# A change to a kernel

A Trainium2 kernel in raw Bass. Each change is traced through the code before it is run; then its result is given, and at the end why.

## The inputs

From the reference program:

~~~python
kernel_name = 'mk_seq_preln_d1_jaxref_r8_a6e762'
~~~

The reference program's inputs, by name, type and shape:

~~~text
L0_attn_x: float32 [4, 1024, 128]
L0_attn_Wq: float32 [128, 128]
L0_attn_bq: float32 [128]
L0_attn_Wk: float32 [128, 128]
L0_attn_bk: float32 [128]
L0_attn_Wv: float32 [128, 128]
L0_attn_bv: float32 [128]
L0_attn_Wo: float32 [128, 128]
L0_attn_bo: float32 [128]
L0_ffn_ln1_scale: float32 [128]
L0_ffn_ln1_shift: float32 [128]
L0_ffn_wq: float32 [128, 128]
L0_ffn_wk: float32 [128, 128]
L0_ffn_wv: float32 [128, 128]
L0_ffn_wo: float32 [128, 128]
L0_ffn_bo: float32 [128]
L0_ffn_ln2_scale: float32 [128]
L0_ffn_ln2_shift: float32 [128]
L0_ffn_gate_w: float32 [128, 8]
L0_ffn_w1: float32 [8, 128, 256]
L0_ffn_w2: float32 [8, 128, 256]
L0_ffn_w3: float32 [8, 256, 128]
~~~

## The kernel

This version passes the check below. Parts that the changes do not touch are left out, as marked.

~~~python
import concourse.bass as bass
from concourse import mybir
from contextlib import ExitStack
def preln_layer_kernel(nc: bass.Bass, x, Wq, bq, Wk, bk, Wv, bv, Wo, bo,
                       ln1_scale, ln1_shift, wq, wk, wv, wo, fbo,
                       ln2_scale, ln2_shift, gate_w, w1, w2, w3, out):
    fp32 = mybir.dt.float32
    bf16 = mybir.dt.bfloat16
    fp32r = mybir.dt.float32r
    ALU = mybir.AluOpType
    ACT = mybir.ActivationFunctionType
    X = mybir.AxisListType.X
    P = 128
    B, S, D = x.shape
    NT = B * S // P
    H, HD = 16, 8
    EX, HID = w1.shape[0], w1.shape[2]
    EPS = 1e-5
    HG = 4
    NG = B * H // HG
    TB = S // P
    Q = 512
    SCALE = HD ** -0.5
    MASKED = -3.0e38
    KS = 96
    KM = 98
    PARTS = [(0, 0), (0, 1), (0, 2), (1, 0), (1, 1), (2, 0)]
    CH = 2
    NC = NT // CH
    W = CH * P
    def wait_alone(eng, semaphore, count):
        eng.wait_ge(semaphore, count)
        if not isinstance(count, int):
            eng.sem_inc(passed)
    def skewed(eng, fs, order=None, peeled=0):
        order = order or list(reversed(range(len(fs))))
        lag = len(fs) - 1
# ... lines 38 to 42 left out
        for i in range(peeled):
            stages(i)
        with eng.Fori(peeled, NC) as i:
            stages(i)
        for i in range(NC, NC + lag):
            stages(i)
    def first(i, n=1):
        return isinstance(i, int) and i < n
    MAXU = []
    for c in (1, 0):
        for t in range(4 * c, TB):
            w = min(Q, (t + 1) * P - c * Q)
            n = {128: 4, 256: 2}.get(w, 1)
            MAXU += [(t, c, i, n, w) for i in range(0, HG, n)]
    EXPG = []
    for c in (1, 0):
        for j in range(4 * (c + 1)):
            w = (c + 1) * Q - max(c * Q, j * P)
            EXPG.append((c, j, w, j >= 4 * c))
    EXPU = [(n, i, {128: 4, 256: 2}.get(EXPG[n][2], 1)) for n in range(len(EXPG))
            for i in range(0, HG, {128: 4, 256: 2}.get(EXPG[n][2], 1))]
    NMU, NEU, NEG = len(MAXU), len(EXPU), len(EXPG)
    LATE_UNITS = sum(1 for u in EXPU if EXPG[u[0]][0] == 1)
    LATE_KEYS = sum(1 for u in MAXU if u[1] == 1)
    NDG = sum(g[3] for g in EXPG)
    UNITS_UNTIL = [sum(1 for u in EXPU if u[0] <= n) for n in range(NEG)]
    DIAG_UNTIL = [sum(g[3] for g in EXPG[:n + 1]) for n in range(NEG)]
    def since(ring, u):
        before = [v for v in range(u) if ring[v] == ring[u]]
        if before:
            return before[-1] + 1
        return max(v for v in range(len(ring)) if ring[v] == ring[u]) + 1 - len(ring)
    PV_LAG = 2
    MAX_BY = 29
    def turn_order():
        order, m, e = [], 0, 0
        for n in range(NEG):
            if n == PV_LAG:
                order.append(("copy_ctx", 1))
            if n == 8 + PV_LAG:
                order.append(("copy_ctx", 0))
            for u in [u for u in EXPU if u[0] == n]:
                order.append(("exp", e))
                e += 1
                while m < min(NMU, e * NMU // MAX_BY):
                    order.append(("max", m))
                    m += 1
            if m == NMU and ("negate_max", 0) not in order:
                order.append(("negate_max", 0))
                turn_at = n + 1
            order.append(("pv", n - PV_LAG))
            if ("negate_max", 0) in order and n == turn_at:
                order.append(("turn_max", 0))
            if n == PV_LAG + 1:
                order.append(("turn_ctx", 1))
            if n == NEG - 1:
                order.append(("turn_ctx", 0))
        return order
    TURN = turn_order()
    EXPB = [e % 3 for e in range(NEU)]
    MAXB = [m % 3 for m in range(NMU)]
    ctx = ExitStack()
    with ctx:
        def sb(name, shape, dt=fp32):
            return ctx.enter_context(nc.sbuf_tensor(name, shape, dt))
        def sem(name):
            return ctx.enter_context(nc.semaphore(name))
        banks = [ctx.enter_context(nc.psum_tensor(f"bank{i}", [P, Q], fp32)) for i in range(8)]
        qparts = nc.dram_tensor("qparts", (2, B, 3, H // HG, HD, HG * Q), bf16, kind="Internal").ap()
        kparts = nc.dram_tensor("kparts", (2, B, 3, H // HG, HD, HG * Q), bf16, kind="Internal").ap()
# ... lines 113 to 129 left out
        fbo_r = sb("fbo_r", [P, D])
        w1_s = sb("w1_s", [P, EX, HID])
        w2_s = sb("w2_s", [P, EX, HID])
        w3_s = sb("w3_s", [P, EX, HID // P, D])
        gate_s = sb("gate_s", [P, EX])
        ffn_in = sem("ffn_weights_loaded")
        passed = sem("passed")
        w_in = sem("weights_loaded")
        consts = sem("consts_ready")
        with ExitStack() as mix, nc.Block() as block:
            def mb(name, shape, dt=fp32):
                return mix.enter_context(nc.sbuf_tensor(name, shape, dt))
            RING = 4
            st0 = mb("st0", [P, NT, 2])
            ve0 = mb("ve0", [P, NT])
            rs0 = mb("rs0", [P, NT])
            h0 = mb("h0", [P, CH, D])
            h0T = mb("h0T", [P, W])
            sqa = mb("sqa", [P, W])
# ... lines 149 to 163 left out
            bT0, bAB, bV, bC, bO, bT1, bQK, bV2 = banks
            x_in = [sem(f"x_loaded{b}") for b in range(B)]
            names = ["bn0_done", "st0_done", "ve0_done", "rs0_done", "h0_done", "h0_turned", "h0T_done", "ab_done",
                     "vproj_done", "sq_done", "sqsum_done", "vb_done", "eqk_done", "coeff_done", "ov_done",
                     "wo_done", "xbo_done", "x1_done", "bn1_done", "st1_done", "ve1_done", "ve2_done", "rstd1_done",
                     "rr_done", "hh_done", "hh_turned", "hT_done", "qk_done", "v_done", "part1_done",
                     "rest_done", "part2_done", "part3_done", "vs_done", "qparts_stored", "kparts_stored", "order_done"]
            s = {n: sem(n) for n in names}
            @block.sync
            def _(sp):
                xv = x.rearrange("b (t p) d -> b p t d", p=P)
                for b in range(B):
                    sp.dma_start(xs[:, b * TB:(b + 1) * TB, :], xv[b]).then_inc(x_in[b], 16)
                for dst, src in ((Wq_s, Wq), (Wk_s, Wk), (Wv_s, Wv), (Wo_s, Wo),
                                 (wq_s, wq), (wk_s, wk), (wv_s, wv), (wo_s, wo)):
                    sp.dma_start(dst[:, :], src).then_inc(w_in, 16)
                for dst, src in ((bq_c, bq), (bk_c, bk), (bv_c, bv), (s1_c, ln1_scale), (t1_c, ln1_shift),
                                 (s2_c, ln2_scale), (t2_c, ln2_shift)):
                    sp.dma_start(dst, src.rearrange("(p a) -> p a", a=1)).then_inc(w_in, 16)
                for dst, src in ((bo_r, bo), (fbo_r, fbo)):
                    sp.dma_start(dst[:, :], src.partition_broadcast(P)).then_inc(w_in, 16)
                qd = qparts.rearrange("h b a g d (i t) -> h b (g d i) a t", i=HG)
                kd = kparts.rearrange("h b a g d (i t) -> h b (g d i) a t", i=HG)
                HC = Q // W
                def store(i):
                    wait_alone(sp, s["part3_done"], 2 * i + 2)
                    for parts, dst, stored in ((qp, qd, s["qparts_stored"]), (kp, kd, s["kparts_stored"])):
                        if not first(i):
                            wait_alone(sp, stored, 16 * i)
                        sp.dma_start(dst[i // HC % 2, i // (2 * HC), :, :, bass.ds(i % HC * W, W)],
                                     parts[:, i % RING]).then_inc(stored, 16)
                store(0)
                with sp.Fori(1, NC) as i:
                    store(i)
                sp.wait_ge(s["qparts_stored"], 16 * NC)
                sp.wait_ge(s["kparts_stored"], 16 * NC)
            @block.gpsimd
            def _(pool):
                g = nc.gpsimd
                g.memset(power[:, :], -0.5).then_inc(consts, 1)
                g.memset(ident[:, :], 0.0).then_inc(consts, 1)
                g.memset(headones[:, :], 1.0).then_inc(consts, 1)
                g.memset(maskb[:, :], 0.0).then_inc(consts, 1)
                pool.wait_ge(consts, 4)
                g.affine_select(out=ident[:, :], in_=ident[:, :], compare_op=ALU.not_equal, fill=1.0,
                                base=0, pattern=[[-1, P]], channel_multiplier=1).then_inc(consts, 1)
                hv = headones[:, :].rearrange("p (h d) -> p h d", d=HD)
                g.affine_select(out=hv, in_=hv, compare_op=ALU.is_ge, fill=0.0, base=0,
                                pattern=[[-HD, H], [0, HD]], channel_multiplier=1).then_inc(consts, 1)
                g.affine_select(out=maskb[:, :], in_=maskb[:, :], compare_op=ALU.is_ge, fill=MASKED,
                                base=0, pattern=[[-1, P]], channel_multiplier=1).then_inc(consts, 1)
                pool.wait_ge(consts, 7)
                g.affine_select(out=hv, in_=hv, compare_op=ALU.is_ge, fill=0.0, base=HD - 1,
                                pattern=[[HD, H], [0, HD]], channel_multiplier=-1).then_inc(consts, 1)
                g.tensor_copy(identb[:, :], ident[:, :]).then_inc(consts, 1)
                pool.wait_ge(s["ve0_done"], 1)
                g.tensor_tensor(rs0[:, :], ve0[:, :], power[:, :], ALU.pow).then_inc(s["rs0_done"], 1)
                pool.wait_ge(w_in, 16 * 17)
                def add_bias(i):
                    wait_alone(pool, s["h0_done"], CH * (i + 1))
                    xc = xs[:, bass.ds(CH * i, CH), :]
                    g.tensor_tensor(xc, xc, bo_r[:, :].unsqueeze(1).to_broadcast([P, CH, D]), ALU.add)\
                        .then_inc(s["xbo_done"], 1)
                skewed(pool, [None, add_bias, None, None, None, None, None])
                pool.wait_ge(s["ve2_done"], 1)
                g.tensor_tensor(rr[:, :], ve2[:, :], power[:, :], ALU.pow).then_inc(s["rr_done"], 1)
                pool.wait_ge(s["ve1_done"], 1)
                g.tensor_tensor(rstd1[:, :], ve1[:, :], power[:, :], ALU.pow).then_inc(s["rstd1_done"], 1)
                def part3(i):
                    for n, (parts, rest) in enumerate(((qp, qr), (kp, kr))):
                        wait_alone(pool, s["part2_done"], 2 * i + n + 1)
                        g.tensor_tensor(parts[:, i % RING, 2, :], rest[:, i % RING, :], parts[:, i % RING, 1, :],
                                        ALU.subtract).then_inc(s["part3_done"], 1)
                skewed(pool, [None, None, None, None, part3])
            @block.vector
            def _(dve):
                v = nc.vector
                for b in range(B):
                    dve.wait_ge(x_in[b], 16)
                    for t in range(b * TB, (b + 1) * TB):
                        v.bn_stats(bn[:, t, :], xs[:, t, :]).then_inc(s["bn0_done"], 1)
                dve.wait_ge(s["bn0_done"], NT)
                for t in range(NT):
                    v.bn_aggr(st0[:, t, :], bn[:, t, :]).then_inc(s["st0_done"], 1)
                dve.wait_ge(s["st0_done"], NT)
                v.tensor_scalar(ve0[:, :], st0[:, :, 1], EPS, None, ALU.add).then_inc(s["ve0_done"], 1)
                dve.wait_ge(s["rs0_done"], 1)
# ... lines 251 to 308 left out
            def _(act):
                a = nc.scalar
                act.wait_ge(w_in, 16 * 17)
                for dst, src in ((wq_p, wq_s), (wk_p, wk_s)):
                    a.copy(dst[:, :].rearrange("p (g d i) -> p g d i", d=HD, i=HG),
                           src[:, :].rearrange("p (g i d) -> p g d i", d=HD, i=HG)).then_inc(s["order_done"], 1)
                def turned(i):
                    act.wait_ge(s["h0_turned"], i + 1)
# ... lines 317 to 350 left out
            def _(pe):
# ... lines 352 to 354 left out
                pe.wait_ge(s["order_done"], 2)
                def turn(i):
                    pe.wait_ge(s["h0_done"], CH * (i + 1))
                    if not first(i):
                        pe.wait_ge(s["h0T_done"], i)
                    for t in range(CH):
                        last = t_.transpose(bT0[:, t * P:(t + 1) * P], h0[:, t, :], ident[:, :])
                    last.then_inc(s["h0_turned"], 1)
# ... lines 363 to 376 left out
                def mix_out(i):
# ... lines 378 to 383 left out
                    last.then_inc(s["wo_done"], 1)
                skewed(pe, [None, turn, project, None, coeff, mix_out, None])
                def turn2(i):
                    pe.wait_ge(s["hh_done"], CH * (i + 1))
# ... lines 388 to 399 left out
                        pe.wait_ge(s["vs_done"], i)
                    for t in range(CH):
                        last = t_.matmul(bV2[:, t * P:(t + 1) * P], hT[:, t * P:(t + 1) * P], wv_s[:, :],
                                         start=True, stop=True)
                    last.then_inc(s["v_done"], 1)
                skewed(pe, [None, turn2, heads, None, None], [1, 2])
        with ExitStack() as at, nc.Block() as block:
            def ab(name, shape, dt=fp32):
                return at.enter_context(nc.sbuf_tensor(name, shape, dt))
            NS = 2
            qop = [ab(f"qop{i}", [P, 2, HG, Q], bf16) for i in range(NS)]
            kop = [ab(f"kop{i}", [P, 2, HG, Q], bf16) for i in range(NS)]
            vop = [ab(f"vop{i}", [P, TB, HG, 32]) for i in range(NS)]
            NP = 4
            probs = [ab(f"probs{i}", [P, HG, Q]) for i in range(NP)]
            negmax = ab("negmax", [P, 2, HG, TB // 2])
            negmax1 = ab("negmax1", [P, HG, TB // 2])
            negparts = ab("negparts", [P, 2, 2, HG, TB // 2], bf16)
            negrows = ab("negrows", [2 * HG * TB, P], bf16)
            ctxT = ab("ctxT", [P, Q])
            recip = ab("recip", [P, 4, HG])
            centred = ab("centred", [P, CH, D])
            scaled = ab("scaled", [P, CH, D])
            expb, maxb, pvb, miscb = banks[0:3], banks[3:6], banks[6], banks[7]
            late_in = [sem(f"late_operands_loaded{i}") for i in range(NS)]
            early_in = [sem(f"early_operands_loaded{i}") for i in range(NS)]
            rows_in = [sem(f"maxrows_loaded{i}") for i in range(NS)]
            names = ["operands_cleared", "operands_ones", "st_done", "exp_done", "select_done", "vop_ready", "pv_done",
                     "ctx_out", "ctx_turned", "recip_done", "ctx_done", "max_done", "maxred_done", "negmax_done",
                     "neghi_done", "neglo_done", "neg_turned", "neg_out", "residual_step"]
            s = {n: sem(n) for n in names}
            CLEARS = 2 * NS
            def turns(eng, body):
                body(0, 0, 0)
                with eng.Fori(0, NG // 2 - 1) as p:
                    body(2 * p + 1, p, 1)
                    body(2 * p + 2, p + 1, 0)
                body(NG - 1, NG // 2 - 1, 1)
            def is_first(g):
                return isinstance(g, int) and g == 0
            def is_last(g):
                return isinstance(g, int) and g == NG - 1
            def nxt(g, k, par):
                return g + 1, (k if par < NS - 1 else k + 1), (par + 1) % NS
            @block.sync
            def _(sp):
                def load(g, par, half):
                    loaded = (late_in if half else early_in)[par]
                    row = 0
                    for part, times in ((0, 3), (1, 2), (2, 1)):
                        dst = [op[par][row:row + times * HD, half].rearrange("p i t -> p (i t)") for op in (qop, kop)]
                        sp.dma_start(dst[0], qparts[half, g // 4, part, g % 4].unsqueeze(0)
                                     .to_broadcast([times, HD, HG * Q])).then_inc(loaded, 16)
                        sp.dma_start(dst[1], kparts[half, g // 4, 0:times, g % 4]).then_inc(loaded, 16)
                        row += times * HD
                def max_rows(g, k, par):
                    sp.wait_ge(s["neg_out"], g + 1)
                    sp.dma_start(qop[par][KS:KM].rearrange("p h i q -> p (h i q)"), negrows[:, :])\
                        .then_inc(rows_in[par], 16)
                sp.wait_ge(s["operands_cleared"], CLEARS)
                for g in range(NS):
                    load(g, g, 1)
                    load(g, g, 0)
                max_rows(0, 0, 0)
                sp.dma_start(gate_s[:, :], gate_w).then_inc(ffn_in, 16)
                sp.dma_start(w1_s[:, :, :], w1.rearrange("e d h -> d e h")).then_inc(ffn_in, 16)
                sp.dma_start(w2_s[:, :, :], w2.rearrange("e d h -> d e h")).then_inc(ffn_in, 16)
                for k in range(HID // P):
                    sp.dma_start(w3_s[:, :, k, :], w3[:, k * P:(k + 1) * P, :].rearrange("e h d -> h e d"))\
                        .then_inc(ffn_in, 16)
                def turn(g, k, par):
                    more = not (isinstance(g, int) and g + 2 >= NG)
                    if more:
                        wait_alone(sp, s["st_done"], NEU * g + LATE_UNITS)
                        load(g + 2, par, 1)
                    if not is_last(g):
                        max_rows(*nxt(g, k, par))
                    if more:
                        wait_alone(sp, s["st_done"], NEU * (g + 1))
                        load(g + 2, par, 0)
                turn(0, 0, 0)
                with sp.Fori(0, NG // 2 - 2) as p:
                    turn(2 * p + 1, p, 1)
                    turn(2 * p + 2, p + 1, 0)
                for g in range(NG - 3, NG):
                    turn(g, g // 2, g % 2)
            @block.gpsimd
            def _(pool):
                g_ = nc.gpsimd
                for i in range(NS):
                    g_.memset(qop[i][:, :, :, :], 0.0).then_inc(s["operands_cleared"], 1)
                    g_.memset(vop[i][:, :, :, :], 0.0).then_inc(s["operands_ones"], 1)
                pool.wait_ge(s["operands_cleared"], CLEARS)
                pool.wait_ge(s["operands_ones"], NS)
                for i in range(NS):
                    g_.memset(kop[i][KS:KM, :, :, :], 1.0).then_inc(s["operands_ones"], 1)
                wait_alone(pool, s["operands_ones"], 2 * NS)
                for i in range(NS):
                    g_.memset(vop[i][:, :, :, HD:HD + 1], 1.0).then_inc(s["operands_ones"], 1)
                def vcopy(g, k, par):
                    if not (isinstance(g, int) and g < 2):
                        wait_alone(pool, s["pv_done"], NEG * (g - 1))
                    src = vs[:, bass.ds((g // 4) * TB, TB), bass.ds((g % 4) * HG * HD, HG * HD)]
                    g_.tensor_copy(vop[par][:, :, :, 0:HD], src.rearrange("p t (i d) -> p t i d", d=HD))\
                        .then_inc(s["vop_ready"], 1)
                wait_alone(pool, s["operands_ones"], 3 * NS)
                vcopy(0, 0, 0)
                def residual(g, step):
                    xc, yc = (a[:, bass.ds(CH * g, CH), :] for a in (xs, yb))
                    mean = stats1[:, bass.ds(CH * g, CH), 0:1].to_broadcast([P, CH, D])
                    rstd = rstd1[:, bass.ds(CH * g, CH)].unsqueeze(2).to_broadcast([P, CH, D])
                    bias = fbo_r[:, :].unsqueeze(1).to_broadcast([P, CH, D])
                    out, a, b, op = ((centred[:, :, :], xc, mean, ALU.subtract),
                                     (scaled[:, :, :], centred[:, :, :], rstd, ALU.mult),
                                     (yc, scaled[:, :, :], bias, ALU.add),
                                     (xc, xc, yc, ALU.add))[step]
                    if not (is_first(g) and step == 0):
                        wait_alone(pool, s["residual_step"], 4 * g + step)
                    g_.tensor_tensor(out, a, b, op).then_inc(s["residual_step"], 1)
                def turn(g, k, par):
                    for n in range(NEG):
                        if n < 4:
                            residual(g, n)
                        if EXPG[n][3]:
                            wait_alone(pool, s["exp_done"], NEU * g + UNITS_UNTIL[n])
                            d = probs[n % NP][:, :, 0:P]
                            g_.affine_select(out=d, in_=d, compare_op=ALU.is_ge, fill=0.0, base=0,
                                             pattern=[[0, HG], [1, P]], channel_multiplier=-1)\
                                .then_inc(s["select_done"], 1)
                        if n == 6 and not is_last(g):
                            vcopy(*nxt(g, k, par))
                turns(pool, turn)
            @block.vector
            def _(dve):
                v = nc.vector
                for i in range(NS):
                    v.memset(kop[i][:, :, :, :], 0.0).then_inc(s["operands_cleared"], 1)
                def max_unit(g, m):
                    t, c, i, n, w = MAXU[m]
                    dve.wait_ge(s["max_done"], NMU * g + m + 1)
                    dst = negmax[:, t // 4, i:i + n, t % 4:t % 4 + 1] if c == 0 else negmax1[:, i:i + n, t - 4:t - 3]
                    src = maxb[MAXB[m]][:, 0:n * w].rearrange("p (i k) -> p i k", i=n)
                    v.tensor_reduce(dst, src, X, ALU.max, negate=True).then_inc(s["maxred_done"], 1)
                def row_max(g):
                    dve.wait_ge(s["maxred_done"], NMU * (g + 1))
                    late = negmax[:, 1, :, :]
                    v.tensor_tensor(late, late, negmax1[:, :, :], ALU.min).then_inc(s["negmax_done"], 1)
                    dve.wait_ge(s["negmax_done"], g + 1)
                    if not is_first(g):
                        dve.wait_ge(s["neg_turned"], g)
                    v.tensor_copy(negparts[:, 0], negmax[:, :, :, :]).then_inc(s["neghi_done"], 1)
                    dve.wait_ge(s["neghi_done"], g + 1)
                    v.tensor_tensor(negparts[:, 1], negmax[:, :, :, :], negparts[:, 0], ALU.subtract)\
                        .then_inc(s["neglo_done"], 1)
                def max_rows_out(g):
                    dve.wait_ge(s["neg_turned"], g + 1)
                    if not is_first(g):
                        dve.wait_ge(*rows_before(g))
                    v.tensor_copy(negrows[:, :], miscb[0:2 * HG * TB, 0:P // 2].bitcast(bf16))\
                        .then_inc(s["neg_out"], 1)
                par_of = {}
                def rows_before(g):
                    par, k = par_of["now"]
                    return rows_in[(par - 1) % NS], 16 * (k if par == 0 else k + 1)
                def normalize(g, half):
                    dve.wait_ge(s["ctx_turned"], 2 * g + half + 1)
                    cv = miscb[:, :].rearrange("p (t i c) -> p t i c", t=4, i=HG)
                    v.reciprocal(recip[:, :, :], cv[:, :, :, HD]).then_inc(s["recip_done"], 1)
                    dve.wait_ge(s["recip_done"], 2 * g + half + 1)
                    first_tile = (g // 4) * TB + (4 if half == 0 else 0)
                    dst = att[:, bass.ds(first_tile, 4), bass.ds((g % 4) * HG * HD, HG * HD)]
                    v.tensor_tensor(dst.rearrange("p t (i d) -> p t i d", d=HD), cv[:, :, :, 0:HD],
                                    recip[:, :, :].unsqueeze(3).to_broadcast([P, 4, HG, HD]), ALU.mult)\
                        .then_inc(s["ctx_done"], 1)
                par_of["now"] = (0, 0)
                for m in range(NMU):
                    max_unit(0, m)
                row_max(0)
                max_rows_out(0)
                def turn(g, k, par):
                    for what, m in TURN:
                        if what == "max" and not is_last(g):
                            max_unit(g + 1, m)
                        if what == "negate_max" and not is_last(g):
                            row_max(g + 1)
                        if what == "turn_max" and not is_last(g):
                            g1, k1, par1 = nxt(g, k, par)
                            par_of["now"] = (par1, k1)
                            max_rows_out(g1)
                        if what == "turn_ctx" and m == 1 and not is_first(g):
                            normalize(g - 1, 1)
                        if what == "turn_ctx" and m == 0:
                            normalize(g, 0)
                turns(dve, turn)
                normalize(NG - 1, 1)
            @block.scalar
            def _(act):
                a = nc.scalar
                def exp_unit(g, e):
                    n, i, heads = EXPU[e]
                    w = EXPG[n][2]
                    if i == 0 and not (is_first(g) and n < NP):
                        act.wait_ge(s["pv_done"], NEG * g + n - NP + 1)
                    act.wait_ge(s["st_done"], NEU * g + e + 1)
                    a.activation(probs[n % NP][:, i:i + heads, 0:w],
                                 expb[EXPB[e]][:, 0:heads * w].rearrange("p (i q) -> p i q", i=heads),
                                 ACT.Exp, scale=SCALE).then_inc(s["exp_done"], 1)
                def ctx_copy(g, half):
                    act.wait_ge(s["pv_done"], NEG * g + (8 if half == 0 else 12))
                    if not (is_first(g) and half == 0):
                        act.wait_ge(s["ctx_turned"], 2 * g + half)
                    a.copy(ctxT[:, :], pvb[:, :]).then_inc(s["ctx_out"], 1)
                def turn(g, k, par):
                    for what, m in TURN:
                        if what == "exp":
                            exp_unit(g, m)
                        if what == "copy_ctx" and m == 1 and not is_first(g):
                            ctx_copy(g - 1, 1)
                        if what == "copy_ctx" and m == 0:
                            ctx_copy(g, 0)
                turns(act, turn)
                ctx_copy(NG - 1, 1)
            @block.tensor
            def _(pe):
                t_ = nc.tensor
                def max_unit(g, k, par, m):
                    t, c, i, n, w = MAXU[m]
                    if m == 0:
                        pe.wait_ge(late_in[par], LOADS * (k + 1))
                    if m == LATE_KEYS:
                        pe.wait_ge(early_in[par], LOADS * (k + 1))
                    if not (is_first(g) and m < 3):
                        pe.wait_ge(s["maxred_done"], NMU * g + since(MAXB, m))
                    diag = c == 1 or t < 4
                    for h in range(n):
                        o = maxb[MAXB[m]][:, h * w:(h + 1) * w]
                        last = t_.matmul(o, qop[par][0:KS, t // 4, i + h, t % 4 * P:(t % 4 + 1) * P],
                                         kop[par][0:KS, c, i + h, 0:w], start=True, stop=not diag)
                        if diag:
                            last = t_.matmul(o[:, w - P:w], identb[:, :], maskb[:, :], start=False, stop=True)
                    last.then_inc(s["max_done"], 1)
                def st_unit(g, par, e):
                    n, i, heads = EXPU[e]
                    c, j, w, _ = EXPG[n]
                    if not (is_first(g) and e < 3):
                        pe.wait_ge(s["exp_done"], NEU * g + since(EXPB, e))
                    for h in range(heads):
                        last = t_.matmul(expb[EXPB[e]][:, h * w:(h + 1) * w],
                                         kop[par][0:KM, j // 4, i + h, j % 4 * P:(j % 4 + 1) * P],
                                         qop[par][0:KM, c, i + h, Q - w:Q], start=True, stop=True)
                    last.then_inc(s["st_done"], 1)
                def pv_group(g, par, n):
                    c, j, w, diag = EXPG[n]
                    if n == 0:
                        pe.wait_ge(s["vop_ready"], g + 1)
                        if not is_first(g):
                            pe.wait_ge(s["ctx_out"], 2 * g)
                    if n == 8:
                        pe.wait_ge(s["ctx_out"], 2 * g + 1)
                    pe.wait_ge(s["exp_done"], NEU * g + UNITS_UNTIL[n])
                    if diag:
                        pe.wait_ge(s["select_done"], NDG * g + DIAG_UNTIL[n])
                    for i in range(HG):
                        last = t_.matmul(pvb[32 * i:32 * i + 32, Q - w:Q], vop[par][:, j, i, :],
                                         probs[n % NP][:, i, 0:w], start=j == 0, stop=j == 4 * c + 3)
                    last.then_inc(s["pv_done"], 1)
                def turn_ctx(g, half):
                    pe.wait_ge(s["ctx_out"], 2 * g + half + 1)
                    if half == 1:
                        pe.wait_ge(s["ctx_done"], 2 * g + 1)
                    elif is_last(g):
                        pe.wait_ge(s["ctx_done"], 2 * g)
                    else:
# ... lines 673 to 676 left out
                def turn_max(g):
                    wait_alone(pe, s["neglo_done"], g + 1)
                    if isinstance(g, int) and g == 1:
                        pe.wait_ge(s["neg_out"], 1)
                    elif not is_first(g):
                        wait_alone(pe, s["ctx_done"], 2 * g - 2)
                    t_.transpose(miscb[0:2 * HG * TB, 0:P // 2].bitcast(bf16),
                                 negparts[:, :, :, :, :].rearrange("p a h i t -> p (a h i t)"), identb[:, :])\
                        .then_inc(s["neg_turned"], 1)
                LOADS = 2 * 3 * 16
                pe.wait_ge(s["operands_ones"], 3 * NS)
                for m in range(NMU):
                    max_unit(0, 0, 0, m)
                turn_max(0)
                def turn(g, k, par):
                    g1, k1, par1 = nxt(g, k, par)
                    pe.wait_ge(rows_in[par], 16 * (k + 1))
                    for what, m in TURN:
                        if what == "exp":
                            st_unit(g, par, m)
                        if what == "max" and not is_last(g):
                            max_unit(g1, k1, par1, m)
                        if what == "pv" and m >= 0:
                            pv_group(g, par, m)
                        if what == "pv" and m < 0 and not is_first(g):
                            pv_group(g - 1, (par - 1) % NS, NEG + m)
                        if what == "turn_ctx" and m == 1 and not is_first(g):
                            turn_ctx(g - 1, 1)
                        if what == "turn_ctx" and m == 0:
                            turn_ctx(g, 0)
                        if what == "turn_max" and not is_last(g):
                            turn_max(g1)
                turns(pe, turn)
                for n in range(NEG - PV_LAG, NEG):
                    pv_group(NG - 1, (NG - 1) % NS, n)
                turn_ctx(NG - 1, 1)
        h2_head = sb("h2_head", [P, NT * P])
        h2_rest = sb("h2_rest", [P, NT * P])
        logits = sb("logits", [P, NT, EX])
        w1_head = sb("w1_head", [P, EX, HID])
        w2_head = sb("w2_head", [P, EX, HID])
        w1_rest = sb("w1_rest", [P, EX, HID])
        w2_rest = sb("w2_rest", [P, EX, HID])
        wts = sb("wts", [P, NT, EX])
        with ExitStack() as fi, nc.Block() as block:
            def fb(name, shape, dt=fp32):
                return fi.enter_context(nc.sbuf_tensor(name, shape, dt))
# ... lines 724 to 746 left out
            @block.gpsimd
            def _(pool):
                g = nc.gpsimd
                for e in range(EX):
                    last = g.memset(rank[:, e:e + 1], float(EX - e))
                last.then_inc(s["rank_done"], 1)
                pool.wait_ge(s["vez_done"], 1)
                g.tensor_tensor(rstd2[:, :], vez[:, :], power[:, :], ALU.pow).then_inc(s["rstd2_done"], 1)
            @block.vector
# ... lines 756 to 801 left out
                def wide(a):
                    return a.unsqueeze(2).to_broadcast([P, NT, EX])
# ... lines 804 to 826 left out
            def _(act):
                a = nc.scalar
                def att_fetch(i):
                    if not first(i):
                        act.wait_ge(s["att_turned"], i)
                    a.copy(attc[:, :, :], att[:, bass.ds(CH * i, CH), :]).then_inc(s["attc_done"], 1)
                def att_copy(i):
                    act.wait_ge(s["att_turned"], i + 1)
                    if not first(i):
                        act.wait_ge(s["wo2_done"], i)
                    a.copy(attT[:, :], bA[:, 0:W]).then_inc(s["attT_done"], 1)
                act.wait_ge(ffn_in, 16 * 5)
                for w, head in ((w1_s, w1_head), (w2_s, w2_head)):
                    a.copy(head[:, :, :].bitcast(fp32r), w[:, :, :]).then_inc(s["w_head_done"], 1)
                skewed(act, [att_fetch, att_copy, None, None])
                def scale_shift(i):
                    act.wait_ge(s["hz_turned"], i + 1)
                    if not first(i):
                        act.wait_ge(s["gate_done"], i)
                        act.wait_ge(s["h2T_done"], i)
                    a.activation(hzT[:, :], bH[:, 0:W], ACT.Identity, bias=t2_c, scale=s2_c).then_inc(s["hzT_done"], 1)
                skewed(act, [None, scale_shift, None])
                act.wait_ge(s["gap_done"], 1)
                a.activation(egap[:, :], gap[:, :], ACT.Exp).then_inc(s["egap_done"], 1)
            @block.tensor
            def _(pe):
                t_ = nc.tensor
                def att_turn(i):
                    pe.wait_ge(s["attc_done"], i + 1)
                    if not first(i):
                        pe.wait_ge(s["attT_done"], i)
                    for t in range(CH):
                        last = t_.transpose(bA[:, t * P:(t + 1) * P], attc[:, t, :], ident[:, :])
                    last.then_inc(s["att_turned"], 1)
                def att_out(i):
                    pe.wait_ge(s["attT_done"], i + 1)
                    if not first(i):
                        pe.wait_ge(s["z_done"], i)
                        pe.wait_ge(s["resid_done"], i)
                    for t in range(CH):
                        last = t_.matmul(bZ[:, t * P:(t + 1) * P], attT[:, t * P:(t + 1) * P], wo_s[:, :],
                                         start=True, stop=True)
                    last.then_inc(s["wo2_done"], 1)
                skewed(pe, [None, att_turn, att_out, None])
                pe.wait_ge(ffn_in, 16 * 5)
                def z_turn(i):
                    pe.wait_ge(s["hz_done"], CH * (i + 1))
                    if not first(i):
                        pe.wait_ge(s["hzT_done"], i)
                    for t in range(CH):
                        last = t_.transpose(bH[:, t * P:(t + 1) * P], hz[:, t, :], ident[:, :])
                    last.then_inc(s["hz_turned"], 1)
                def gate(i):
                    pe.wait_ge(s["hzT_done"], i + 1)
                    if not first(i):
                        pe.wait_ge(s["logits_done"], i)
                    for t in range(CH):
                        last = t_.matmul(bG[:, t * EX:(t + 1) * EX], hzT[:, t * P:(t + 1) * P], gate_s[:, :],
                                         start=True, stop=True)
                    last.then_inc(s["gate_done"], 1)
                skewed(pe, [None, z_turn, gate])
        with ExitStack() as ff, nc.Block() as block:
            def eb(name, shape, dt=fp32):
                return ff.enter_context(nc.sbuf_tensor(name, shape, dt))
            NCH = NT * P // Q
            TQ = Q // P
            KH = HID // P
            NU = EX * KH
# ... lines 895 to 901 left out
            UPB = [u % 3 for u in range(NU - 1)] + [1]
            names = ["up_done", "silu_done", "hid_done", "down_done", "acc_done", "chunk_ready", "out_stored"]
            s = {n: sem(n) for n in names}
            def is_first(c):
                return isinstance(c, int) and c == 0
            @block.sync
            def _(sp):
                ov = out.rearrange("b s d -> (b s) d").rearrange("(c t p) d -> c p t d", p=P, t=TQ)
                with sp.Fori(0, NCH) as c:
                    sp.wait_ge(s["acc_done"], EX * TQ * (c + 1))
                    sp.dma_start(ov[c], outb[:, :, :]).then_inc(s["out_stored"], 16)
                sp.wait_ge(s["out_stored"], 16 * NCH)
            @block.gpsimd
            def _(pool):
                g = nc.gpsimd
                def chunk(c):
                    if not is_first(c):
                        wait_alone(pool, s["acc_done"], EX * TQ * c)
                    g.tensor_copy(wc[:, :, :], wts[:, bass.ds(c * TQ, TQ), :]).then_inc(s["chunk_ready"], 1)
                    g.tensor_copy(base[:, :, :], xs[:, bass.ds(c * TQ, TQ), :]).then_inc(s["chunk_ready"], 1)
                chunk(0)
                with pool.Fori(1, NCH) as c:
                    chunk(c)
            @block.scalar
            def _(act):
                a = nc.scalar
                def chunk(c):
                    for u in range(NU):
                        act.wait_ge(s["up_done"], NU * c + u + 1)
                        if not (is_first(c) and u < 2):
                            act.wait_ge(s["hid_done"], NU * c + u - 1)
                        a.activation(silu[u % 2][:, :], gb[UPB[u]][:, :], ACT.Silu).then_inc(s["silu_done"], 1)
                chunk(0)
                with act.Fori(1, NCH) as c:
                    chunk(c)
            @block.vector
            def _(dve):
                v = nc.vector
                def hidden(c, u):
                    e, k = divmod(u, KH)
                    dve.wait_ge(s["silu_done"], NU * c + u + 1)
                    if k == 0 and not (is_first(c) and e < 2):
                        dve.wait_ge(s["down_done"], EX * c + e - 1)
                    v.tensor_tensor(hid[e % 2][:, k, :], ub[UPB[u]][:, :], silu[u % 2][:, :], ALU.mult)\
                        .then_inc(s["hid_done"], 1)
                def combine(c, e):
                    dve.wait_ge(s["down_done"], EX * c + e + 1)
                    if e == 0:
                        dve.wait_ge(s["chunk_ready"], 2 * c + 2)
                    if e > 0:
                        dve.wait_ge(s["acc_done"], TQ * (EX * c + e))
                    if e == EX - 1 and not is_first(c):
                        dve.wait_ge(s["out_stored"], 16 * c)
                    src = base if e == 0 else acc
                    dst = outb if e == EX - 1 else acc
                    for t in range(TQ):
                        v.scalar_tensor_tensor(dst[:, t, :], ob[e % 2][:, t * P:(t + 1) * P], wc[:, t, e:e + 1],
                                               src[:, t, :], ALU.mult, ALU.add).then_inc(s["acc_done"], 1)
                def chunk(c):
                    for e in range(EX):
                        for k in range(KH):
                            hidden(c, e * KH + k)
                        if e > 0:
                            combine(c, e - 1)
                        elif not is_first(c):
                            combine(c - 1, EX - 1)
                chunk(0)
                with dve.Fori(1, NCH) as c:
                    chunk(c)
                combine(NCH - 1, EX - 1)
            @block.tensor
            def _(pe):
                t_ = nc.tensor
                def up(c, e):
                    for k in range(KH):
                        u = e * KH + k
                        if not (is_first(c) and u < 3):
                            pe.wait_ge(s["hid_done"], NU * c + since(UPB, u))
                        for o, w_head, w_rest in ((gb, w1_head, w1_rest), (ub, w2_head, w2_rest)):
                            products = ((w_head, h2_head), (w_head, h2_rest), (w_rest, h2_head))
                            for n, (w, h) in enumerate(products):
                                last = t_.matmul(o[UPB[u]][:, :], w[:, e, k * P:(k + 1) * P].bitcast(fp32r),
                                                 h[:, bass.ds(c * Q, Q)].bitcast(fp32r), start=n == 0, stop=n == 2)
                        last.then_inc(s["up_done"], 1)
                def down(c, e):
                    pe.wait_ge(s["hid_done"], KH * (EX * c + e + 1))
                    if not (is_first(c) and e < 2):
                        pe.wait_ge(s["acc_done"], TQ * (EX * c + e - 1))
                    for t in range(TQ):
                        for k in range(KH):
                            last = t_.matmul(ob[e % 2][:, t * P:(t + 1) * P], hid[e % 2][:, k, t * P:(t + 1) * P],
                                             w3_s[:, e, k, :], start=k == 0, stop=k == KH - 1)
                    last.then_inc(s["down_done"], 1)
                def chunk(c):
                    for e in range(EX):
                        up(c, e)
                        if e > 0:
                            down(c, e - 1)
                        elif not is_first(c):
                            down(c - 1, EX - 1)
                chunk(0)
                with pe.Fori(1, NCH) as c:
                    chunk(c)
                down(NCH - 1, EX - 1)
_INS = ['x', 'Wq', 'bq', 'Wk', 'bk', 'Wv', 'bv', 'Wo', 'bo']
_FFN = ['ln1_scale', 'ln1_shift', 'wq', 'wk', 'wv', 'wo', 'bo', 'ln2_scale', 'ln2_shift', 'gate_w', 'w1', 'w2', 'w3']
_ALL = ['L0_attn_' + n for n in _INS] + ['L0_ffn_' + n for n in _FFN]
def kernel(**inputs):
# ... lines 1010 to 1015 left out
    for name in _ALL:
        a = _np.ascontiguousarray(inputs[name])
        arrays[f"in_{name}"] = a
        args.append(nc.dram_tensor(f"in_{name}", a.shape, _mybir.dt.from_np(a.dtype), kind="ExternalInput").ap())
    shape = inputs['L0_attn_x'].shape
    args.append(nc.dram_tensor("out_dram", shape, _mybir.dt.float32, kind="ExternalOutput").ap())
# ... lines 1022 to 1025 left out
~~~

## The check

Each version is built for the chip and then run in the instruction-level simulator with its race detector on. The run must end, and the outputs must be finite and agree with the reference within bounds. A version can fail by a data race, a semaphore race, a deadlock, NaN or inf, wrong values, a read of memory that it has not written, or a refusal by the build. The simulator fills memory that was never written with NaN and refuses most reads of bytes that still belong to an earlier tile. The race detector takes semaphore waits and drains, with what follows from them, as order. Queue order serves between TensorE's matmuls and transposes, except in the row-tile case below; on another engine it does not order a compute instruction's write after an earlier compute instruction's read, whatever the distance. It also counts as data races, when nothing orders them, two engines on one PSUM bank and 32-partition quadrant, reads included; two matmuls from different row tiles of one tiling mode into one bank and quadrant; and two Pool instructions in which different Q7 cores both read or both write the same 16 partitions, the cores being counted from each operand's start partition. A wait on an engine's compute instruction covers its earlier compute instructions. Most reads of SBUF or PSUM bytes last written under another tensor's name are refused, padding included.

## Change 1, to the kernel above

~~~diff
--- before.py
+++ after.py
@@ -73,9 +73,9 @@
             return before[-1] + 1
         return max(v for v in range(len(ring)) if ring[v] == ring[u]) + 1 - len(ring)
     PV_LAG = 2
-    MAX_BY = 29
+    AHEAD = LATE_KEYS
     def turn_order():
-        order, m, e = [], 0, 0
+        order, m, e, turn_at = [], AHEAD, 0, NEG
         for n in range(NEG):
             if n == PV_LAG:
                 order.append(("copy_ctx", 1))
@@ -84,19 +84,23 @@
             for u in [u for u in EXPU if u[0] == n]:
                 order.append(("exp", e))
                 e += 1
-                while m < min(NMU, e * NMU // MAX_BY):
+                if m < NMU:
                     order.append(("max", m))
-                    m += 1
-            if m == NMU and ("negate_max", 0) not in order:
+                elif m < NMU + AHEAD:
+                    order.append(("max_ahead", m - NMU))
+                m += 1
+            if m >= NMU and turn_at == NEG:
                 order.append(("negate_max", 0))
                 turn_at = n + 1
             order.append(("pv", n - PV_LAG))
-            if ("negate_max", 0) in order and n == turn_at:
+            if n == turn_at:
                 order.append(("turn_max", 0))
             if n == PV_LAG + 1:
                 order.append(("turn_ctx", 1))
             if n == NEG - 1:
                 order.append(("turn_ctx", 0))
+        for u in range(max(m - NMU, 0), AHEAD):
+            order.append(("max_ahead", u))
         return order
     TURN = turn_order()
     EXPB = [e % 3 for e in range(NEU)]
@@ -136,6 +140,12 @@
         passed = sem("passed")
         w_in = sem("weights_loaded")
         consts = sem("consts_ready")
+        operands = ctx.enter_context(ExitStack())
+        NS = 2
+        qop = [operands.enter_context(nc.sbuf_tensor(f"qop{i}", [P, 2, HG, Q], bf16)) for i in range(NS)]
+        kop = [operands.enter_context(nc.sbuf_tensor(f"kop{i}", [P, 2, HG, Q], bf16)) for i in range(NS)]
+        vop = [operands.enter_context(nc.sbuf_tensor(f"vop{i}", [P, TB, HG, 32], fp32)) for i in range(NS)]
+        cleared = sem("operands_cleared")
         with ExitStack() as mix, nc.Block() as block:
             def mb(name, shape, dt=fp32):
                 return mix.enter_context(nc.sbuf_tensor(name, shape, dt))
@@ -218,6 +228,15 @@
                 g.tensor_copy(identb[:, :], ident[:, :]).then_inc(consts, 1)
                 pool.wait_ge(s["ve0_done"], 1)
                 g.tensor_tensor(rs0[:, :], ve0[:, :], power[:, :], ALU.pow).then_inc(s["rs0_done"], 1)
+                for i in range(NS):
+                    for a in (qop[i][:, :, :, :], vop[i][:, :, :, :]):
+                        g.memset(a, 0.0).then_inc(cleared, 1)
+                pool.wait_ge(cleared, 3 * NS)
+                for i in range(NS):
+                    g.memset(kop[i][KS:KM, :, :, :], 1.0).then_inc(cleared, 1)
+                pool.wait_ge(cleared, 4 * NS)
+                for i in range(NS):
+                    g.memset(vop[i][:, :, :, HD:HD + 1], 1.0).then_inc(cleared, 1)
                 pool.wait_ge(w_in, 16 * 17)
                 def add_bias(i):
                     wait_alone(pool, s["h0_done"], CH * (i + 1))
@@ -238,6 +257,8 @@
             @block.vector
             def _(dve):
                 v = nc.vector
+                for i in range(NS):
+                    v.memset(kop[i][:, :, :, :], 0.0).then_inc(cleared, 1)
                 for b in range(B):
                     dve.wait_ge(x_in[b], 16)
                     for t in range(b * TB, (b + 1) * TB):
@@ -406,10 +427,6 @@
         with ExitStack() as at, nc.Block() as block:
             def ab(name, shape, dt=fp32):
                 return at.enter_context(nc.sbuf_tensor(name, shape, dt))
-            NS = 2
-            qop = [ab(f"qop{i}", [P, 2, HG, Q], bf16) for i in range(NS)]
-            kop = [ab(f"kop{i}", [P, 2, HG, Q], bf16) for i in range(NS)]
-            vop = [ab(f"vop{i}", [P, TB, HG, 32]) for i in range(NS)]
             NP = 4
             probs = [ab(f"probs{i}", [P, HG, Q]) for i in range(NP)]
             negmax = ab("negmax", [P, 2, HG, TB // 2])
@@ -424,21 +441,23 @@
             late_in = [sem(f"late_operands_loaded{i}") for i in range(NS)]
             early_in = [sem(f"early_operands_loaded{i}") for i in range(NS)]
             rows_in = [sem(f"maxrows_loaded{i}") for i in range(NS)]
-            names = ["operands_cleared", "operands_ones", "st_done", "exp_done", "select_done", "vop_ready", "pv_done",
+            names = ["st_done", "exp_done", "select_done", "vop_ready", "pv_done",
                      "ctx_out", "ctx_turned", "recip_done", "ctx_done", "max_done", "maxred_done", "negmax_done",
                      "neghi_done", "neglo_done", "neg_turned", "neg_out", "residual_step"]
             s = {n: sem(n) for n in names}
-            CLEARS = 2 * NS
             def turns(eng, body):
                 body(0, 0, 0)
-                with eng.Fori(0, NG // 2 - 1) as p:
+                with eng.Fori(0, NG // 2 - 2) as p:
                     body(2 * p + 1, p, 1)
                     body(2 * p + 2, p + 1, 0)
-                body(NG - 1, NG // 2 - 1, 1)
+                for g in range(NG - 3, NG):
+                    body(g, g // 2, g % 2)
             def is_first(g):
                 return isinstance(g, int) and g == 0
             def is_last(g):
                 return isinstance(g, int) and g == NG - 1
+            def has_two_after(g):
+                return not (isinstance(g, int) and g + 2 >= NG)
             def nxt(g, k, par):
                 return g + 1, (k if par < NS - 1 else k + 1), (par + 1) % NS
             @block.sync
@@ -456,7 +475,6 @@
                     sp.wait_ge(s["neg_out"], g + 1)
                     sp.dma_start(qop[par][KS:KM].rearrange("p h i q -> p (h i q)"), negrows[:, :])\
                         .then_inc(rows_in[par], 16)
-                sp.wait_ge(s["operands_cleared"], CLEARS)
                 for g in range(NS):
                     load(g, g, 1)
                     load(g, g, 0)
@@ -468,7 +486,7 @@
                     sp.dma_start(w3_s[:, :, k, :], w3[:, k * P:(k + 1) * P, :].rearrange("e h d -> h e d"))\
                         .then_inc(ffn_in, 16)
                 def turn(g, k, par):
-                    more = not (isinstance(g, int) and g + 2 >= NG)
+                    more = has_two_after(g)
                     if more:
                         wait_alone(sp, s["st_done"], NEU * g + LATE_UNITS)
                         load(g + 2, par, 1)
@@ -477,32 +495,16 @@
                     if more:
                         wait_alone(sp, s["st_done"], NEU * (g + 1))
                         load(g + 2, par, 0)
-                turn(0, 0, 0)
-                with sp.Fori(0, NG // 2 - 2) as p:
-                    turn(2 * p + 1, p, 1)
-                    turn(2 * p + 2, p + 1, 0)
-                for g in range(NG - 3, NG):
-                    turn(g, g // 2, g % 2)
+                turns(sp, turn)
             @block.gpsimd
             def _(pool):
                 g_ = nc.gpsimd
-                for i in range(NS):
-                    g_.memset(qop[i][:, :, :, :], 0.0).then_inc(s["operands_cleared"], 1)
-                    g_.memset(vop[i][:, :, :, :], 0.0).then_inc(s["operands_ones"], 1)
-                pool.wait_ge(s["operands_cleared"], CLEARS)
-                pool.wait_ge(s["operands_ones"], NS)
-                for i in range(NS):
-                    g_.memset(kop[i][KS:KM, :, :, :], 1.0).then_inc(s["operands_ones"], 1)
-                wait_alone(pool, s["operands_ones"], 2 * NS)
-                for i in range(NS):
-                    g_.memset(vop[i][:, :, :, HD:HD + 1], 1.0).then_inc(s["operands_ones"], 1)
                 def vcopy(g, k, par):
                     if not (isinstance(g, int) and g < 2):
                         wait_alone(pool, s["pv_done"], NEG * (g - 1))
                     src = vs[:, bass.ds((g // 4) * TB, TB), bass.ds((g % 4) * HG * HD, HG * HD)]
                     g_.tensor_copy(vop[par][:, :, :, 0:HD], src.rearrange("p t (i d) -> p t i d", d=HD))\
                         .then_inc(s["vop_ready"], 1)
-                wait_alone(pool, s["operands_ones"], 3 * NS)
                 vcopy(0, 0, 0)
                 def residual(g, step):
                     xc, yc = (a[:, bass.ds(CH * g, CH), :] for a in (xs, yb))
@@ -532,8 +534,6 @@
             @block.vector
             def _(dve):
                 v = nc.vector
-                for i in range(NS):
-                    v.memset(kop[i][:, :, :, :], 0.0).then_inc(s["operands_cleared"], 1)
                 def max_unit(g, m):
                     t, c, i, n, w = MAXU[m]
                     dve.wait_ge(s["max_done"], NMU * g + m + 1)
@@ -576,10 +576,14 @@
                     max_unit(0, m)
                 row_max(0)
                 max_rows_out(0)
+                for m in range(AHEAD):
+                    max_unit(1, m)
                 def turn(g, k, par):
                     for what, m in TURN:
                         if what == "max" and not is_last(g):
                             max_unit(g + 1, m)
+                        if what == "max_ahead" and has_two_after(g):
+                            max_unit(g + 2, m)
                         if what == "negate_max" and not is_last(g):
                             row_max(g + 1)
                         if what == "turn_max" and not is_last(g):
@@ -684,10 +688,11 @@
                                  negparts[:, :, :, :, :].rearrange("p a h i t -> p (a h i t)"), identb[:, :])\
                         .then_inc(s["neg_turned"], 1)
                 LOADS = 2 * 3 * 16
-                pe.wait_ge(s["operands_ones"], 3 * NS)
                 for m in range(NMU):
                     max_unit(0, 0, 0, m)
                 turn_max(0)
+                for m in range(AHEAD):
+                    max_unit(1, 0, 1, m)
                 def turn(g, k, par):
                     g1, k1, par1 = nxt(g, k, par)
                     pe.wait_ge(rows_in[par], 16 * (k + 1))
@@ -696,6 +701,8 @@
                             st_unit(g, par, m)
                         if what == "max" and not is_last(g):
                             max_unit(g1, k1, par1, m)
+                        if what == "max_ahead" and has_two_after(g):
+                            max_unit(*nxt(g1, k1, par1), m)
                         if what == "pv" and m >= 0:
                             pv_group(g, par, m)
                         if what == "pv" and m < 0 and not is_first(g):
@@ -710,6 +717,7 @@
                 for n in range(NEG - PV_LAG, NEG):
                     pv_group(NG - 1, (NG - 1) % NS, n)
                 turn_ctx(NG - 1, 1)
+        operands.close()
         h2_head = sb("h2_head", [P, NT * P])
         h2_rest = sb("h2_rest", [P, NT * P])
         logits = sb("logits", [P, NT, EX])
~~~

### Trace

1. The hunks in order.
- `turn_order`: `MAX_BY` goes; `AHEAD = LATE_KEYS`; a new item `max_ahead`; `negate_max` and `turn_max` move.
- `qop`, `kop`, `vop` move to an `operands` stack opened before the mix block; one semaphore `cleared`.
- The mix block's Pool and Vector queues take over the memsets of these tensors.
- The attention block loses its declarations, `operands_cleared`, `operands_ones`, their waits and memsets.
- `turns` peels three last groups instead of one; `has_two_after` is new; the sync queue uses `turns`.
- Vector and Tensor: 11 max units of group 1 before the turns, `max_ahead` units of g+2 inside them (`negmax1`, banks 3 to 5).
- `operands.close()` before `h2_head`.

2. Numbers, with TB = 8 (the constants 4, 8 and 12 fit it). `MAXU` for c = 1 has 1+2+4+4 = 11 units; c = 0 has 1+2+4+4+16 = 27. So NMU = 38, AHEAD = 11. `EXPU` has 27 units for n = 0..7 and 4+4+2+1 = 11 for n = 8..11, so NEU = 38, LATE_UNITS = 27. In `turn_order` m starts at 11. Exps 0..26 carry max 11..37; at the end of n = 7 m = 38, so `negate_max` goes there with turn_at = 8. Exps 27..37 carry `max_ahead` 0..10. m ends at 49, so the trailing loop is `range(11, 11)`, empty. `turn_max` comes at n = 8 after pv 6.

3. Is every max unit issued once, in global order? Group 0: all 38 up front. Group 1: 0..10 up front, 11..37 in turn 0. Group 2: 0..10 in turn 0, 11..37 in turn 1. At g = NG-2 `has_two_after` is false and max 11..37 of NG-1 run, its first 11 having run in turn NG-3. At NG-1 nothing runs. `max_done` and `maxred_done` therefore still count 38g+m+1, on both queues in the same order.

4. Do the three banks of `maxb` stay ordered? `MAXB[m] = m % 3`. For m = 0 the previous user is 36, giving 37-38 = -1 and a wait for 38g-1; m = 1 waits 38g; m = 2 waits 38g-2. Each is the count just after the Vector read of the bank's previous contents. Unit (1, 0) in the prologue waits for 37, the count group 0 supplies. No bank is entered while the Vector engine reads it.

5. `turns` by hand. The loop over p from 0 to NG/2-3 covers g = 1..NG-4; then NG-3, NG-2, NG-1 with `g // 2, g % 2`. NG-3 is odd, so par 1 and k = (NG-4)/2, continuing k = p. The largest symbolic g has g+2 = NG-2, so treating `has_two_after` as true there is right. `nxt` twice from (g, k, 0) gives (g+1, k, 1), then (g+2, k+1, 0); from par 1 likewise k+1 on the same slot. The prologue's `max_unit(1, 0, 1, m)` awaits 96 on `late_in[1]`, one full load of 6 DMAs of 16.

6. Could `max_ahead` read operands not yet loaded, or overwritten ones? Its units have c = 1 and t = 4..7, so they read `qop[par][0:KS, 1, ...]` and `kop[par][0:KS, 1, ...]`: late halves only. m == 0 waits `late_in[par] >= 96*(k+2)`. That load is issued after `st_done >= 38g+27`. The st units left, 27..37, have c = 0 and j < 4, so they touch half 0 of both tensors. Max units of g that read the late q half ran in turn g-1, earlier on the Tensor queue than the awaited st unit. The next load into this half waits for st units of g+2, which follow. Rows 96 and 97, written by `max_rows`, lie outside `0:KS`. The late half is safe.

7. Can that wait hang? The sync queue enters turn g after `st_done >= 38g` and needs only 27 st units more; Tensor issues exp 27 before `max_ahead` 0. The 27 units need exp results, which need pv up to n-4, all earlier in TURN. Sync's `max_rows(g+1)` comes after the late load, so it cannot hold that load back. Then `neg_out` g+2 comes from `max_rows_out` at n = 8, which needs `neg_turned` from `turn_max` after pv 6. Vector reaches that point after `max_ahead` 0..3, already issued on Tensor. No cycle.

8. Does `max_ahead` spoil `negmax1` before `row_max(g+1)` has used it? `negate_max` is at n = 7, before any ahead unit. Queue order alone is not enough on Vector: for the race detector it does not order a compute instruction's write after an earlier compute instruction's read, whatever the distance. Here `dve.wait_ge(s["negmax_done"], g + 1)` follows the op that reads `negmax1`, inside `row_max`, so the later `tensor_reduce` is ordered. In the prologue the same wait covers group 0.

9. `negmax` itself is still read by the copy and the subtract. Ahead units have c = 1 and do not write it. Unit 11, the first c = 0, runs one turn later, after `max_rows_out` waited on `neg_turned`, which Tensor raises after `neglo_done`. `negparts` is overwritten only after `neg_turned >= g`. Ordered.

10. `miscb` with the earlier transpose: `turn_max(g+1)` at n = 8 waits `ctx_done >= 2g`, the count after `normalize(g-1, 1)`, whose `turn_ctx` is at n = 3. For g+1 = 1 it waits `neg_out >= 1`. `turn_ctx(g, 0)` stays at n = 11, still after `turn_max`; its else branch is partly left out, and its position relative to `turn_max` is unchanged. The item moved one group earlier without passing another user of bank 7.

11. The memsets. `cleared` gets 4 from Pool and 2 from Vector, so 6 = `3 * NS` needs all of them; 8 = `4 * NS` needs both `kop` ones. No other increment can satisfy either. Does Pool core counting bite? The `kop[i][KS:KM]` memset starts at partition 96, so core 0 writes there, where core 6 wrote in full-height memsets. The wait for 6 separates it from those and from `rs0`; the wait for 8 separates it from the `vop` ones and everything after. Both `kop` ones use the same core. The GPSIMD page of the Trainium skill says that consecutive Pool instructions are no barrier between cores, and such a wait orders them. Vector's memsets depend on nothing, so Pool cannot stall.

12. The removed waits: sync's before loading, Tensor's before max units, Pool's before `vcopy`. The writes now belong to the mix block and the readers to the next one. That boundary already carries cross-engine data: `vcopy(0, 0, 0)` reads `vs`. The tensors keep one name from memset to last read; kop rows 48..95 stay zero, rows 96..97 one, `vop` column HD one.

13. Space and lifetime. Operands take 4 × 8192 + 2 × 4096 = 40960 bytes per partition, now also during mix. The attention block's total is unchanged. Mix tensors are partly left out, so their total cannot be formed; printed ones are of a few KiB. At `operands.close()` both inner stacks are closed, so the release is last-in first-out, and `h2_head` lands as before over bytes it must write first; the exit of `ctx` finds an empty stack.

14. Weighing: no fault followed from any step. The riskiest new access is the ahead units' read of the late operand halves, closed by `pe.wait_ge(late_in[par], LOADS * (k + 1))` with load gated on `NEU * g + LATE_UNITS`. What remains is the unseen mix space total and the block boundary. The forecast is a pass.

Verdict before the run: it passes the check (chance of passing: 86 in 100).

### Result

The version passed the check.

## Why change 1 passed

A near version failed with a data race:

~~~text
RaceCondition: Serialization hazard (Pool instruction with Q7 core 0 writing SBUF partitions 96-111 then Pool instruction with Q7 core 6 writing SBUF partitions 96-111): the earlier instruction is Pool instruction #22 and engine Pool is only synchronized with Pool instructions through #21 when the current instruction issues; two Q7 cores both reading, or both writing, the same 16 SBUF partitions at the same time can corrupt data and hang the Pool engine (seen on trn2 hardware). Make the Pool engine wait for the earlier instruction's completion before it issues the current one.
Earlier instruction:
[cut]
~~~

From that version to this one:

~~~diff
--- before.py
+++ after.py
@@ -230,9 +230,11 @@
                 g.tensor_tensor(rs0[:, :], ve0[:, :], power[:, :], ALU.pow).then_inc(s["rs0_done"], 1)
                 for i in range(NS):
-                    for a in (qop[i][:, :, :, :], kop[i][:, :, :, :], vop[i][:, :, :, :]):
+                    for a in (qop[i][:, :, :, :], vop[i][:, :, :, :]):
                         g.memset(a, 0.0).then_inc(cleared, 1)
                 pool.wait_ge(cleared, 3 * NS)
                 for i in range(NS):
                     g.memset(kop[i][KS:KM, :, :, :], 1.0).then_inc(cleared, 1)
+                pool.wait_ge(cleared, 4 * NS)
+                for i in range(NS):
                     g.memset(vop[i][:, :, :, HD:HD + 1], 1.0).then_inc(cleared, 1)
                 pool.wait_ge(w_in, 16 * 17)
@@ -256,4 +258,6 @@
             def _(dve):
                 v = nc.vector
+                for i in range(NS):
+                    v.memset(kop[i][:, :, :, :], 0.0).then_inc(cleared, 1)
                 for b in range(B):
                     dve.wait_ge(x_in[b], 16)
~~~

The likeliest break is the moved memsets on Pool. `g.memset(kop[i][KS:KM, :, :, :], 1.0)` starts at partition 96, so Q7 core 0 writes partitions 96-111. A full-height memset such as `vop[i][:, :, :, HD:HD + 1]` starts at 0, so core 6 writes those partitions. The rule, from the message: two Pool instructions in which different Q7 cores write the same 16 partitions need a wait on the earlier one's completion. The GPSIMD page supports the mechanism: consecutive Pool instructions are no barrier between cores.

In the near version one loop issued the `kop` ones and then the `vop` ones with no wait between them, and the message names core 0 then core 6, both writing 96-111. The passing version splits the loop and puts `pool.wait_ge(cleared, 4 * NS)` between: 4 Pool zero memsets, 2 Vector memsets and 2 `kop` ones make 8, so the wait is met only when all have finished. `pool.wait_ge(cleared, 3 * NS)` orders the full-height zero memsets before the `kop` ones in the same way. In the kernel before the change, `wait_alone(pool, s["operands_ones"], 2 * NS)` stood in that place.

The same edit moved the `kop` zeroing to Vector; the message does not concern that.

On a chip. No chip run of this version is shown, and a pass in the simulator leaves that open.

The trace in hindsight. The forecast was right. Step 11 decided it: it counted cores from partition 96 and closed both neighbours with the waits for 6 and 8.

Step 7 says Vector reaches `max_rows_out` "after `max_ahead` 0..3"; n = 8 holds the four exps 27..30, so that recounts correctly.

Step 6 is inexact in "Max units of g that read the late q half ran in turn g-1": units 0..10 of g read it too, and they ran in turn g-2, or in the prologue for g = 0 and 1. They are still earlier on the Tensor queue, so its conclusion holds.

Step 10's "The item moved one group earlier" holds only for a group n of `EXPG`, not for a group g as step 3 uses the word. Under the old order m reached 38 at exp 28, the 29th, in n = 8, so `turn_max` stood at n = 9; it now stands at n = 8, one n earlier in the same turn.

Step 13 rested on left-out mix tensors for space, and step 10 partly on the left-out lines of `turn_ctx`. The pass settles the space doubt and, for the simulator, the block boundary of step 12.

To carry over. When Pool memsets are moved or merged, count the Q7 cores from each operand's start partition and check that a completion wait stands between a memset starting at partition 96 and a full-height one on either side.
